# A change to a kernel

A Trainium2 kernel in Tile for eight cores. Each change is traced through the code before it is run; then its result is given, and at the end why.

## The inputs

From the reference program:

~~~python
kernel_name = 'mk_conv_preact_d2_conv_nhwc512_r2_6c1608'
~~~

The reference program's inputs, by name, type and shape, before any split over the cores:

~~~text
x: bfloat16 [8, 32, 32, 256]
L0_conv_qkv_w: bfloat16 [768, 256]
L0_conv_qkv_b: bfloat16 [768]
L0_conv_bias_table: bfloat16 [225, 16]
L1_conv_W: bfloat16 [256, 256]
L1_conv_b: bfloat16 [256]
~~~

## The kernel

This version passes the check below.

~~~python
import numpy as np
import ml_dtypes
from concourse import mybir
import concourse.bass as bass
from concourse.masks import make_identity
from concourse.replica_groups import get_cc_xor_peer_info
ALU = mybir.AluOpType
ACT = mybir.ActivationFunctionType
BF = mybir.dt.bfloat16
F32 = mybir.dt.float32
GROUP = [list(range(8))]
def input_shard_spec():
    return {"x": (None, "hbm", ("core_a", "core_b"), None)}
def _consts():
    sel = np.zeros((128, 128), np.float32)
    for j in range(64):
        for w in range(2):
            sel[(7 - j // 8) * 15 + 7 - j % 8, w * 64 + j] = 1.0
    gm = np.kron(np.eye(16), np.full((8, 8), 1.0 / 8192.0)).astype(np.float32)
    half = (np.arange(128) % 32 < 16).astype(np.float32)
    f = np.zeros((128, 132), np.float32)
    f[:, :128] = gm
    f[:, 128] = half
    f[:, 129] = 1.0 - half
    f[:, 130] = 1e-5
    mask = np.zeros((8, 128, 64), np.float32)
    for core in range(8):
        for w in range(2):
            wr, wc = 2 * (core % 2) + w, core // 2
            reg = np.zeros((8, 8))
            if wr == 3:
                reg[4:, :] += 2
            if wc == 3:
                reg[:, 4:] += 1
            reg = reg.reshape(64)
            mask[core, w * 64:(w + 1) * 64] = -100.0 * (reg[:, None] != reg[None, :])
    return sel.astype(ml_dtypes.bfloat16), f, mask.astype(ml_dtypes.bfloat16)
def kernel(tc, ins, outs):
    nc = tc.nc
    out = outs[0]
    x = ins["x"]
    qkv_w, qkv_b = ins["L0_conv_qkv_w"], ins["L0_conv_qkv_b"]
    btab, lw, lb = ins["L0_conv_bias_table"], ins["L1_conv_W"], ins["L1_conv_b"]
    sel_np, fc_np, mask_np = _consts()
    sel_d = nc.inline_tensor(sel_np, name="c_sel")
    fc_d = nc.inline_tensor(fc_np, name="c_f32")
    mask_d = nc.inline_tensor(mask_np, name="c_mask")
    units = [(t, 1) for t in range(8)]
    db = [nc.dram_tensor(f"db{u}", [n, 32, 32, 256], BF) for u, (_, n) in enumerate(units)]
    pid = nc.sync.partition_id()
    with (
        tc.sbuf_pool(name="const", bufs=1) as cp,
        tc.sbuf_pool(name="work", bufs=2) as wp,
        tc.psum_pool(name="spsum", bufs=1) as sp,
        tc.psum_pool(name="wpsum", bufs=4) as pp,
    ):
        nc.scalar.preload_act_table_set("natural_log_exp_and_others")
        xs = cp.tile([128, 8, 256], BF, name="xs")
        xr = x.rearrange("t r c d -> (r c) t d")
        nc.sync.dma_start(out=xs[:, 0:4, :], in_=xr[:, 0:4, :])
        nc.scalar.dma_start(out=xs[:, 4:8, :], in_=xr[:, 4:8, :])
        ones_t = cp.tile([128, 1], BF, name="ones_t")
        nc.gpsimd.memset(ones_t[:], 1.0)
        onesr = cp.tile([1, 128], BF, name="onesr")
        nc.gpsimd.memset(onesr[:], 1.0)
        ident = cp.tile([128, 128], BF, name="ident")
        make_identity(nc, ident[:])
        vx = [cp.tile([128, 2, 16, 17], BF, name=f"vx{i}") for i in range(2)]
        for v in vx:
            nc.gpsimd.memset(v[:, :, :, 16:17], 1.0)
        wraw = cp.tile([128, 6, 256], BF, name="wraw")
        nc.sync.dma_start(out=wraw[:], in_=qkv_w.rearrange("(a p) c -> p a c", p=128))
        fc = cp.tile([128, 132], F32, name="fc")
        nc.sync.dma_start(out=fc[:], in_=fc_d[:])
        sel = cp.tile([128, 128], BF, name="sel")
        nc.sync.dma_start(out=sel[:], in_=sel_d[:])
        mk = cp.tile([128, 64], BF, name="mk")
        nc.sync.dma_start(out=mk[:], in_=mask_d[bass.ds(pid, 1)].rearrange("a p f -> (a p) f"))
        qb = cp.tile([1, 256], BF, name="qb")
        nc.sync.dma_start(out=qb[:], in_=bass.AP(tensor=qkv_b[:].tensor, offset=0, ap=[[0, 1], [1, 256]]))
        vb = cp.tile([128, 256], BF, name="vb")
        lraw = cp.tile([128, 2, 256], BF, name="lraw")
        lbr = cp.tile([1, 256], BF, name="lbr")
        bg = cp.tile([113, 1024], BF, name="bg")
        gm, m_e, m_o, eps = fc[:, 0:128], fc[:, 128:129], fc[:, 129:130], fc[:, 130:131]
        x1 = [cp.tile([128, 2, 256], BF, name=f"x1_{p}") for p in range(4)]
        xT = [cp.tile([128, 8, 128], BF, name=f"xT{h}") for h in range(2)]
        wT = [cp.tile([128, 768], BF, name=f"wT{h}") for h in range(2)]
        lT = cp.tile([128, 2, 256], BF, name="lT")
        bm = cp.tile([128, 4, 4, 64], BF, name="bm")
        rz = cp.tile([128, 8, 16], F32, name="rz")
        qs = cp.tile([128, 2], F32, name="qs")
        qp = cp.tile([1, 256], BF, name="qp")
        gat1 = cp.tile([128, 8, 32], F32, name="gat1")
        gat2 = [cp.tile([128, 8, 8], F32, name=f"gat2_{p}") for p in range(4)]
        st = {}
        def bank(name, dt=F32):
            return pp.tile([128, 512 if dt == F32 else 1024], dt, name=name, tag="wk")
        def gs_reduce(key, gat, n):
            s = wp.tile([128, n], F32, name=f"s{n}")
            st["red", key] = nc.vector.tensor_reduce(out=s[:], in_=gat[:].rearrange("p r f -> p f r"), axis=mybir.AxisListType.X, op=ALU.add)
            st["s", key] = s
        def gs_mm(key, n):
            ps = bank("gs")
            nc.tensor.matmul(ps[:, 0:n], lhsT=gm, rhs=st["s", key][:], start=True, stop=True)
            st["gs", key] = ps
        def gs_var(key, n):
            n2, ps = n // 2, st["gs", key]
            m = wp.tile([128, n2], F32, name=f"m{n}")
            nc.vector.tensor_copy(m[:], ps[:, 0:n2])
            v = wp.tile([128, n2], F32, name=f"v{n}")
            nc.vector.tensor_tensor(out=v[:], in0=m[:], in1=m[:], op=ALU.mult)
            nc.vector.tensor_tensor(out=v[:], in0=ps[:, n2:n], in1=v[:], op=ALU.subtract)
            st["mv", key] = (m, v)
        def gs_rstd(key, n):
            m, v = st["mv", key]
            r = wp.tile([128, n // 2], F32, name=f"r{n}")
            nc.scalar.activation(out=v[:], in_=v[:], func=ACT.Ln, bias=eps)
            nc.scalar.activation(out=r[:], in_=v[:], func=ACT.Exp, scale=-0.5)
            st["r", key] = r
        def gs_shift(key, n):
            m, _ = st["mv", key]
            b = wp.tile([128, n // 2], F32, name=f"b{n}")
            nc.vector.scalar_tensor_tensor(out=b[:], in0=m[:], scalar=-1.0, in1=st["r", key][:], op0=ALU.mult, op1=ALU.mult)
            st["b", key] = b
        with tc.collective(
            replica_groups=GROUP,
            shared_outs=[d[:] for d in db] + [gat1[:]] + [g[:] for g in gat2],
            sems=13,
        ) as cc, tc.manual_schedule():
            sq = [cp.tile([128, n, 256], BF, name=f"sq{k}") for k, n in enumerate((4, 2, 2))]
            nc.vector.tensor_tensor(out=sq[0][:], in0=xs[:, 0:4, :], in1=xs[:, 0:4, :], op=ALU.mult)
            nc.vector.tensor_tensor(out=sq[1][:], in0=xs[:, 4:6, :], in1=xs[:, 4:6, :], op=ALU.mult)
            nc.scalar.activation(out=sq[2][:], in_=xs[:, 6:8, :], func=ACT.Square)
            stat1_ps = bank("stat1")
            xTp = [sp.tile([128, 1024], BF, name=f"xTp{h}", offset=2048 * h) for h in range(2)]
            wTp = [sp.tile([128, 1024], BF, name=f"wTp{h}", offset=4096 + 2048 * h) for h in range(2)]
            def stat1(s, k, t0, n, off):
                for t in range(t0, t0 + n):
                    for hf in range(2):
                        col = k * 16 + hf * 8 + t
                        nc.tensor.matmul(stat1_ps[:, col:col + 1], lhsT=s[:, t - off, hf * 128:(hf + 1) * 128], rhs=ones_t[:], start=True, stop=True)
            def xtr(hf, ts):
                for t in ts:
                    nc.tensor.transpose(xTp[hf][:, t * 128:(t + 1) * 128], xs[:, t, hf * 128:(hf + 1) * 128], ident[:])
            stat1(xs, 0, 0, 4, 0)
            xtr(0, range(4))
            stat1(sq[0], 1, 0, 4, 0)
            stat1(xs, 0, 4, 4, 0)
            stat1(sq[1], 1, 4, 2, 4)
            stat1(sq[2], 1, 6, 2, 6)
            st1 = cp.tile([128, 32], F32, name="st1")
            nc.vector.tensor_copy(st1[:], stat1_ps[:, 0:32])
            inc = cc.remote_dma_broadcast_einops(gat1[:], st1[:], remote_sem=cc.sems[0], repeat="R p f -> S p R f")
            cc.wait_inc(cc.sems[0], inc, acquire=[gat1[:]])
            bsrc = btab[:, :].tensor
            for lo, n in ((0, 112), (112, 1)):
                nc.gpsimd.dma_start(
                    out=bg[lo:lo + n, :].rearrange("p (a b) -> p a b", a=8),
                    in_=bass.AP(tensor=bsrc, offset=lo * 16, ap=[[16, n], [240, 8], [1, 128]]))
            nc.gpsimd.dma_start(out=vb[:], in_=bass.AP(tensor=qkv_b[:].tensor, offset=512, ap=[[0, 128], [1, 256]]))
            nc.gpsimd.dma_start(out=lraw[:], in_=lw.rearrange("(a p) c -> p a c", p=128))
            nc.gpsimd.dma_start(out=lbr[:], in_=bass.AP(tensor=lb[:].tensor, offset=0, ap=[[0, 1], [1, 256]]))
            def fill(n):
                ps = bank("fill")
                for _ in range(n):
                    nc.tensor.matmul(ps[:, 0:256], lhsT=ident[:], rhs=xs[:, 0, :], start=True, stop=True)
            def wtr(hf):
                for a in range(6):
                    c0 = (a // 2) * 256
                    if a < 4:
                        dst = wTp[hf][:, c0:c0 + 256].rearrange("p (tt g e) -> p g tt e", tt=2, g=4)[:, 2 * (a % 2):2 * (a % 2) + 2]
                        idn = ident[:].rearrange("p (g tt e) -> p g tt e", g=2, tt=2)
                    else:
                        dst = wTp[hf][:, a * 128:(a + 1) * 128]
                        idn = ident[:]
                    nc.tensor.transpose(dst, wraw[:, a, hf * 128:(hf + 1) * 128], idn)
            xtr(0, range(4, 8))
            nc.scalar.copy(xT[0][:], xTp[0][:].rearrange("p (t k) -> p t k", t=8))
            xtr(1, range(8))
            nc.vector.tensor_copy(xT[1][:], xTp[1][:].rearrange("p (t k) -> p t k", t=8))
            wtr(0)
            fill(4)
            nc.scalar.copy(wT[0][:, 256:768], wTp[0][:, 256:768])
            gs_reduce("g1", gat1, 32)
            gs_mm("g1", 32)
            gs_var("g1", 32)
            wtr(1)
            fill(6)
            gs_rstd("g1", 32)
            nc.vector.tensor_scalar(out=wT[0][:, 0:256], in0=wTp[0][:, 0:256], scalar1=0.25, scalar2=None, op0=ALU.mult)
            gs_shift("g1", 32)
            r1, b1 = st["r", "g1"], st["b", "g1"]
            def xn_stage(p, engs):
                xn = cp.tile([128, 2, 256], BF, name=f"xn{p}")
                st[p, "xn"] = xn
                for k, (hf, im) in enumerate(((0, 0), (1, 0), (0, 1), (1, 1))):
                    c = hf * 8 + 2 * p + im
                    o, i = xn[:, hf, im * 128:(im + 1) * 128], xT[hf][:, 2 * p + im, :]
                    if engs[k] == "A":
                        nc.scalar.activation(out=o, in_=i, func=ACT.Identity, scale=r1[:, c:c + 1], bias=b1[:, c:c + 1])
                    else:
                        e = nc.gpsimd if engs[k] == "P" else nc.vector
                        e.tensor_scalar(out=o, in0=i, scalar1=r1[:, c:c + 1], scalar2=b1[:, c:c + 1], op0=ALU.mult, op1=ALU.add)
            def proj(p, names="kq"):
                xn = st[p, "xn"]
                for nm in names:
                    base = 256 if nm == "k" else 0
                    dst = bank(nm)
                    st[p, nm + "ps"] = dst
                    for tt in range(2):
                        for hf in range(2):
                            w = wT[hf][:, base + tt * 128:base + (tt + 1) * 128]
                            nc.tensor.matmul(dst[:, tt * 256:(tt + 1) * 256], lhsT=w, rhs=xn[:, hf, :], start=(hf == 0), stop=(hf == 1))
            def proj_v(p):
                xn = st[p, "xn"]
                psv = bank("v")
                st[p, "vps"] = psv
                for im in range(2):
                    for hf in range(2):
                        nc.tensor.matmul(psv[:, im * 256:(im + 1) * 256], lhsT=xn[:, hf, im * 128:(im + 1) * 128], rhs=wT[hf][:, 512:768], start=(hf == 0), stop=(hf == 1))
            def evac_k(p):
                keo = wp.tile([128, 2, 512], BF, name="keo")
                st[p, "keo"] = keo
                for eo, m in enumerate((m_e, m_o)):
                    nc.scalar.activation(out=keo[:, eo, :], in_=st[p, "kps"][:], func=ACT.Copy, scale=m)
            def evac_q(p):
                q = wp.tile([128, 2, 256], BF, name="q")
                st[p, "q"] = q
                nc.vector.tensor_tensor(out=q[:], in0=st[p, "qps"][:].rearrange("p (a b) -> p a b", a=2), in1=qs[:, :, None].to_broadcast([128, 2, 256]), op=ALU.add)
            def evac_v(p):
                nc.vector.tensor_tensor(
                    out=vx[p % 2][:, :, :, 0:16], in0=st[p, "vps"][:].rearrange("p (a h d) -> p a h d", a=2, h=16),
                    in1=vb[:].rearrange("p (h d) -> p h d", h=16)[:, None].to_broadcast([128, 2, 16, 16]), op=ALU.add)
            def scores(p):
                sb = sp.tile([128, 4, 2, 4, 64], F32, name="sb", offset=0)
                st[p, "sb"] = sb
                keo, q = st[p, "keo"], st[p, "q"]
                for c in range(4):
                    for g in range(4):
                        nc.tensor.matmul(
                            sb[c * 32:(c + 1) * 32, g].rearrange("p a b c -> p a (b c)"), lhsT=ident[g * 32:(g + 1) * 32, g * 32:(g + 1) * 32],
                            rhs=bm[g * 32:(g + 1) * 32, c].rearrange("p h i -> p (h i)")[:, None, :].to_broadcast([32, 2, 256]),
                            start=True, stop=False, skip_group_check=True)
                for im in range(2):
                    for tt in range(2):
                        for eo in range(2):
                            for w in range(2):
                                for g in range(4):
                                    o = tt * 256 + im * 128 + w * 64
                                    nc.tensor.matmul(
                                        sb[w * 64:(w + 1) * 64, g, im, tt * 2 + eo, :],
                                        lhsT=keo[g * 32:(g + 1) * 32, eo, o:o + 64],
                                        rhs=q[g * 32:(g + 1) * 32, tt, im * 128 + w * 64:im * 128 + w * 64 + 64],
                                        start=False, stop=True, skip_group_check=True)
            def expo(p, im):
                at = wp.tile([128, 4, 4, 64], BF, name=f"at{im}")
                st[p, "at", im] = at
                nc.scalar.activation(out=at[:], in_=st[p, "sb"][:, :, im], func=ACT.Exp)
            def av_mm(p, ph):
                if ph == 0:
                    for im in range(2):
                        st[p, "av", im] = bank("av")
                for h in range(16):
                    for im in range(2):
                        w = ph ^ im
                        at = st[p, "at", im]
                        nc.tensor.matmul(
                            st[p, "av", im][w * 64:(w + 1) * 64, h * 17:h * 17 + 17],
                            lhsT=at[w * 64:(w + 1) * 64, h // 4, h % 4, :],
                            rhs=vx[p % 2][w * 64:(w + 1) * 64, im, h, :],
                            start=True, stop=True)
            def norm(p, im):
                t = 2 * p + im
                a3 = st[p, "av", im][:, 0:272].rearrange("p (h d) -> p h d", h=16)
                y = wp.tile([128, 256], BF, name="y")
                nc.vector.reciprocal(rz[:, t, :], a3[:, :, 16])
                nc.vector.tensor_tensor(out=y[:].rearrange("p (h d) -> p h d", h=16), in0=a3[:, :, 0:16], in1=rz[:, t, :, None].to_broadcast([128, 16, 16]), op=ALU.mult)
                nc.vector.tensor_tensor(out=x1[p][:, im, :], in0=y[:], in1=xs[:, t, :], op=ALU.add)
            def squares(p, eng):
                sq1 = wp.tile([128, 2, 256], BF, name="sq1")
                st[p, "sq1"] = sq1
                eng.tensor_tensor(out=sq1[:], in0=x1[p][:], in1=x1[p][:], op=ALU.mult)
            def stats2(p):
                ps = bank("st2p")
                for k, src in enumerate((x1[p], st[p, "sq1"])):
                    for im in range(2):
                        for hf in range(2):
                            c = k * 4 + hf * 2 + im
                            nc.tensor.matmul(ps[:, c:c + 1], lhsT=src[:, im, hf * 128:(hf + 1) * 128], rhs=ones_t[:], start=True, stop=True)
                st2 = wp.tile([128, 8], F32, name="st2")
                nc.vector.tensor_copy(st2[:], ps[:, 0:8])
                inc = cc.remote_dma_broadcast_einops(gat2[p][:], st2[:], remote_sem=cc.sems[1 + p], repeat="R p f -> S p R f")
                cc.wait_inc(cc.sems[1 + p], inc, acquire=[gat2[p][:]])
            def x1_tr(p):
                ps = bank("x1T", BF)
                st[p, "x1T"] = ps
                for im in range(2):
                    for hf in range(2):
                        j = hf * 2 + im
                        nc.tensor.transpose(ps[:, j * 128:(j + 1) * 128], x1[p][:, im, hf * 128:(hf + 1) * 128], ident[:])
            def x1_norm(p, im, engs):
                if im == 0:
                    st[p, "x1n"] = wp.tile([128, 2, 256], BF, name="x1n")
                x1n, r2, b2, x1T = st[p, "x1n"], st["r", p], st["b", p], st[p, "x1T"]
                for hf in range(2):
                    j = hf * 2 + im
                    o, i = x1n[:, hf, im * 128:(im + 1) * 128], x1T[:, j * 128:(j + 1) * 128]
                    if engs[hf] == "A":
                        nc.scalar.activation(out=o, in_=i, func=ACT.Identity, scale=r2[:, j:j + 1], bias=b2[:, j:j + 1])
                    else:
                        nc.vector.tensor_scalar(out=o, in0=i, scalar1=r2[:, j:j + 1], scalar2=b2[:, j:j + 1], op0=ALU.mult, op1=ALU.add)
            def linear(p, im):
                x1n = st[p, "x1n"]
                if im == 0:
                    st[p, "h"] = bank("h")
                h = st[p, "h"][:, im * 256:(im + 1) * 256]
                nc.tensor.matmul(h, lhsT=onesr[:], rhs=lbr[:], start=True, stop=False)
                for hf in range(2):
                    nc.tensor.matmul(h, lhsT=x1n[:, hf, im * 128:(im + 1) * 128], rhs=lT[:, hf, :], start=False, stop=(hf == 1))
            def send(unit, o):
                t0, n = units[unit]
                for arm in tc.SwitchCoreId(engines=[mybir.EngineType.Pool], n=128):
                    r = arm.logical % 8
                    pe = get_cc_xor_peer_info(arm.logical, r)
                    dst = db[unit][:, (r % 2) * 16:(r % 2) * 16 + 16, (r // 2) * 8:(r // 2) * 8 + 8, :].rearrange("n r c d -> r c n d")
                    cc.remote_dma(dst, o, remote_sem=cc.sems[5 + unit], pid=pe.peer_pid, routing_id=pe.peer_routing_id, dma_engine_mask=pe.peer_dma_mask)
                    if r == 0:
                        k = sum(bin(get_cc_xor_peer_info(arm.logical + k, k).peer_dma_mask).count("1") for k in range(8))
                        cc.wait_inc(cc.sems[5 + unit], k, acquire=[db[unit][:]])
            def store(t, after=None):
                d = nc.sync.dma_start(
                    out=out[t].rearrange("h w c -> (h w c)").rearrange("(a b) -> a b", a=64),
                    in_=db[t][0].rearrange("h w c -> (h w c)").rearrange("(a b) -> a b", a=64), cond=(pid == 0))
                if after is not None:
                    tc.add_manual_dep(
                        d.ins, after.ins.name, mybir.DependencyInfo(mybir.DependencyClass.Sync, mybir.DependencyReason.DATA),
                        reason="the statistics go ahead of the image")
            def lif(p, im):
                t = 2 * p + im
                h = st[p, "h"][:, im * 256:(im + 1) * 256]
                u = wp.tile([128, 256], F32, name=f"u{im}")
                st["u", t] = u
                if t == 0:
                    nc.vector.tensor_copy(u[:], h)
                else:
                    nc.vector.scalar_tensor_tensor(out=u[:], in0=st["v"][:], scalar=0.5, in1=h, op0=ALU.mult, op1=ALU.add)
                if t < 7:
                    v = wp.tile([128, 256], F32, name="vs")
                    nc.vector.scalar_tensor_tensor(out=v[:], in0=u[:], scalar=2.0, in1=u[:], op0=ALU.is_lt, op1=ALU.mult)
                    st["v"] = v
            def spike(p, im, eng):
                t = 2 * p + im
                u = st["u", t]
                o = wp.tile([128, 256], BF, name=f"o{im}")
                if eng is nc.gpsimd:
                    spk = wp.tile([128, 256], BF, name="spk")
                    eng.tensor_scalar(out=spk[:], in0=u[:], scalar1=2.0, scalar2=None, op0=ALU.is_ge)
                    eng.tensor_tensor(out=o[:], in0=spk[:], in1=x1[p][:, im, :], op=ALU.add)
                else:
                    eng.scalar_tensor_tensor(out=o[:], in0=u[:], scalar=2.0, in1=x1[p][:, im, :], op0=ALU.is_ge, op1=ALU.add)
                send(t, o[:])
            xn_stage(0, "ADDP")
            nc.scalar.copy(wT[1][:, 256:768], wTp[1][:, 256:768])
            nc.vector.tensor_scalar(out=wT[1][:, 0:256], in0=wTp[1][:, 0:256], scalar1=0.25, scalar2=None, op0=ALU.mult)
            for half in range(2):
                ps = bank("bsel")
                for cc_ in range(2):
                    c = half * 2 + cc_
                    for k in range(2):
                        for g in range(4):
                            o = ps[g * 32:(g + 1) * 32, cc_ * 256:(cc_ + 1) * 256]
                            if k == 0:
                                nc.tensor.matmul(o, lhsT=sel[0:113, c * 32:(c + 1) * 32], rhs=bg[:].rearrange("p (i g h) -> p i g h", g=4, h=4)[:, :, g, :], start=True, stop=False, skip_group_check=True)
                            else:
                                nc.tensor.matmul(o, lhsT=ident[:, c * 32:(c + 1) * 32], rhs=mk[:, :, None].to_broadcast([128, 64, 4]), start=False, stop=True, skip_group_check=True)
                o, i = bm[:, half * 2:half * 2 + 2].rearrange("p c h i -> p c i h"), ps[:].rearrange("p (c i h) -> p c i h", c=2, h=4)
                if half == 0:
                    nc.scalar.copy(o, i)
                else:
                    nc.vector.tensor_copy(o, i)
            nc.gpsimd.tensor_copy(qp[:].rearrange("p (tt g e) -> p g tt e", tt=2, g=4), qb[:].rearrange("p (g tt e) -> p g tt e", tt=2, g=4))
            for p in range(1, 4):
                xn_stage(p, "PPPP")
            proj(0)
            proj_v(0)
            ps = bank("qsp")
            for tt in range(2):
                nc.tensor.matmul(ps[:, tt:tt + 1], lhsT=qp[:, tt * 128:(tt + 1) * 128], rhs=onesr[:, 0:1], start=True, stop=True)
            nc.vector.tensor_scalar(out=qs[:], in0=ps[:, 0:2], scalar1=0.25, scalar2=None, op0=ALU.mult)
            evac_k(0)
            evac_q(0)
            evac_v(0)
            for i in range(4):
                a, b = i - 1, i - 2
                scores(i)
                expo(i, 0)
                expo(i, 1)
                if i < 3:
                    proj(i + 1, "k")
                    evac_k(i + 1)
                if a >= 0:
                    stats2(a)
                if i == 3:
                    spike(0, 1, nc.gpsimd)
                if i < 3:
                    proj(i + 1, "q")
                    evac_q(i + 1)
                if i < 3:
                    proj_v(i + 1)
                av_mm(i, 0)
                if a >= 0:
                    gs_reduce(a, gat2[a], 8)
                    gs_mm(a, 8)
                if a == 2:
                    store(0, st["red", 2])
                    store(1, st["red", 2])
                if i < 3:
                    evac_v(i + 1)
                if b >= 0:
                    linear(b, 0)
                    linear(b, 1)
                if i == 0:
                    ltp = bank("ltp", BF)
                    for hf in range(2):
                        for k in range(2):
                            nc.tensor.transpose(ltp[:, hf * 256 + k * 128:hf * 256 + (k + 1) * 128], lraw[:, k, hf * 128:(hf + 1) * 128], ident[:])
                    nc.vector.tensor_copy(lT[:], ltp[:, 0:512].rearrange("p (a b) -> p a b", a=2))
                if a >= 0:
                    gs_var(a, 8)
                    gs_rstd(a, 8)
                av_mm(i, 1)
                norm(i, 0)
                if a >= 0:
                    x1_tr(a)
                    gs_shift(a, 8)
                    x1_norm(a, 0, "AA")
                if b >= 0:
                    lif(b, 0)
                    spike(b, 0, nc.gpsimd)
                norm(i, 1)
                squares(i, nc.vector)
                if a >= 0:
                    x1_norm(a, 1, "DD")
                if b >= 0:
                    lif(b, 1)
            linear(2, 0)
            linear(2, 1)
            stats2(3)
            spike(1, 1, nc.gpsimd)
            lif(2, 0)
            spike(2, 0, nc.vector)
            x1_tr(3)
            gs_reduce(3, gat2[3], 8)
            for t in range(2, 4):
                store(t, st["red", 3])
            gs_mm(3, 8)
            gs_var(3, 8)
            gs_rstd(3, 8)
            lif(2, 1)
            gs_shift(3, 8)
            x1_norm(3, 0, "AD")
            linear(3, 0)
            x1_norm(3, 1, "AD")
            linear(3, 1)
            spike(2, 1, nc.vector)
            store(4)
            store(5)
            lif(3, 0)
            spike(3, 0, nc.vector)
            store(6)
            lif(3, 1)
            spike(3, 1, nc.vector)
            store(7)
~~~

## The check

Each version is built for the chip and then run in the instruction-level simulator with its race detector on. The run must end, and the outputs must be finite and agree with the reference within bounds. A version can fail by a data race, a semaphore race, a deadlock, NaN or inf, wrong values, a read of memory that it has not written, or a refusal by the build. The simulator fills memory that was never written with NaN and refuses most reads of bytes that still belong to an earlier tile. Tile gives a tile its slot at its first write; tiles of one tag take their slots in the order in which the code first writes them, while other ready work may be reordered; a deadlock over slots is found when the kernel is built. The race detector takes semaphore waits and drains, with what follows from them, as order. Queue order serves between TensorE's matmuls and transposes, except in the row-tile case below; on another engine it does not order a compute instruction's write after an earlier compute instruction's read, whatever the distance. It also counts as data races, when nothing orders them, two engines on one PSUM bank and 32-partition quadrant, reads included; two matmuls from different row tiles of one tiling mode into one bank and quadrant; and two Pool instructions in which different Q7 cores both read or both write the same 16 partitions, the cores being counted from each operand's start partition. A wait on an engine's compute instruction covers its earlier compute instructions. Most reads of SBUF or PSUM bytes last written under another tensor's name are refused, padding included.

## Change 1, to the kernel above

~~~diff
--- before.py
+++ after.py
@@ -52,7 +52,7 @@
         tc.sbuf_pool(name="const", bufs=1) as cp,
         tc.sbuf_pool(name="work", bufs=2) as wp,
         tc.psum_pool(name="spsum", bufs=1) as sp,
-        tc.psum_pool(name="wpsum", bufs=4) as pp,
+        tc.psum_pool(name="wpsum", bufs=1) as pp,
     ):
         nc.scalar.preload_act_table_set("natural_log_exp_and_others")
         xs = cp.tile([128, 8, 256], BF, name="xs")
@@ -83,6 +83,7 @@
         lbr = cp.tile([1, 256], BF, name="lbr")
         bg = cp.tile([113, 1024], BF, name="bg")
         gm, m_e, m_o, eps = fc[:, 0:128], fc[:, 128:129], fc[:, 129:130], fc[:, 130:131]
+        xv = [cp.tile([128, 2, 256], BF, name=f"xv{p}") for p in range(4)]
         x1 = [cp.tile([128, 2, 256], BF, name=f"x1_{p}") for p in range(4)]
         xT = [cp.tile([128, 8, 128], BF, name=f"xT{h}") for h in range(2)]
         wT = [cp.tile([128, 768], BF, name=f"wT{h}") for h in range(2)]
@@ -94,14 +95,19 @@
         gat1 = cp.tile([128, 8, 32], F32, name="gat1")
         gat2 = [cp.tile([128, 8, 8], F32, name=f"gat2_{p}") for p in range(4)]
         st = {}
-        def bank(name, dt=F32):
-            return pp.tile([128, 512 if dt == F32 else 1024], dt, name=name, tag="wk")
+        place = {"q": "X", "av0": "X", "stat1": "X", "st2p": "Y", "av1": "Y", "qsp": "Y", "gs": 1, "k": 0, "h": "Z", "x1T": "Z", "ltp": "Z", "bsel1": "Z"}
+        def bank(name, dt=F32, at=None):
+            at = place.get(name, "W") if at is None else at
+            shape = [128, 512 if dt == F32 else 1024]
+            if isinstance(at, int):
+                return sp.tile(shape, dt, name=f"{name}_{at}", offset=2048 * at)
+            return pp.tile(shape, dt, name=name, tag=at)
         def gs_reduce(key, gat, n):
             s = wp.tile([128, n], F32, name=f"s{n}")
             st["red", key] = nc.vector.tensor_reduce(out=s[:], in_=gat[:].rearrange("p r f -> p f r"), axis=mybir.AxisListType.X, op=ALU.add)
             st["s", key] = s
         def gs_mm(key, n):
-            ps = bank("gs")
+            ps = bank("gs", at="Y" if key == "g1" else None)
             nc.tensor.matmul(ps[:, 0:n], lhsT=gm, rhs=st["s", key][:], start=True, stop=True)
             st["gs", key] = ps
         def gs_var(key, n):
@@ -229,9 +235,9 @@
                 st[p, "q"] = q
                 nc.vector.tensor_tensor(out=q[:], in0=st[p, "qps"][:].rearrange("p (a b) -> p a b", a=2), in1=qs[:, :, None].to_broadcast([128, 2, 256]), op=ALU.add)
             def evac_v(p):
-                nc.vector.tensor_tensor(
-                    out=vx[p % 2][:, :, :, 0:16], in0=st[p, "vps"][:].rearrange("p (a h d) -> p a h d", a=2, h=16),
-                    in1=vb[:].rearrange("p (h d) -> p h d", h=16)[:, None].to_broadcast([128, 2, 16, 16]), op=ALU.add)
+                nc.scalar.copy(vx[p % 2][:, :, :, 0:16], st[p, "vps"][:].rearrange("p (a h d) -> p a h d", a=2, h=16))
+            def xv_stage(p):
+                nc.gpsimd.tensor_tensor(out=xv[p][:], in0=xs[:, 2 * p:2 * p + 2, :], in1=vb[:, None, :].to_broadcast([128, 2, 256]), op=ALU.add)
             def scores(p):
                 sb = sp.tile([128, 4, 2, 4, 64], F32, name="sb", offset=0)
                 st[p, "sb"] = sb
@@ -260,7 +266,7 @@
             def av_mm(p, ph):
                 if ph == 0:
                     for im in range(2):
-                        st[p, "av", im] = bank("av")
+                        st[p, "av", im] = bank(f"av{im}")
                 for h in range(16):
                     for im in range(2):
                         w = ph ^ im
@@ -270,13 +276,16 @@
                             lhsT=at[w * 64:(w + 1) * 64, h // 4, h % 4, :],
                             rhs=vx[p % 2][w * 64:(w + 1) * 64, im, h, :],
                             start=True, stop=True)
-            def norm(p, im):
-                t = 2 * p + im
-                a3 = st[p, "av", im][:, 0:272].rearrange("p (h d) -> p h d", h=16)
-                y = wp.tile([128, 256], BF, name="y")
-                nc.vector.reciprocal(rz[:, t, :], a3[:, :, 16])
-                nc.vector.tensor_tensor(out=y[:].rearrange("p (h d) -> p h d", h=16), in0=a3[:, :, 0:16], in1=rz[:, t, :, None].to_broadcast([128, 16, 16]), op=ALU.mult)
-                nc.vector.tensor_tensor(out=x1[p][:, im, :], in0=y[:], in1=xs[:, t, :], op=ALU.add)
+            def norm(p):
+                ims = range(2)
+                a3 = [st[p, "av", im][:, 0:272].rearrange("p (h d) -> p h d", h=16) for im in ims]
+                y = [wp.tile([128, 256], BF, name=f"y{im}") for im in ims]
+                for im in ims:
+                    nc.vector.reciprocal(rz[:, 2 * p + im, :], a3[im][:, :, 16])
+                for im in ims:
+                    nc.vector.tensor_tensor(out=y[im][:].rearrange("p (h d) -> p h d", h=16), in0=a3[im][:, :, 0:16], in1=rz[:, 2 * p + im, :, None].to_broadcast([128, 16, 16]), op=ALU.mult)
+                for im in ims:
+                    nc.vector.tensor_tensor(out=x1[p][:, im, :], in0=y[im][:], in1=xv[p][:, im, :], op=ALU.add)
             def squares(p, eng):
                 sq1 = wp.tile([128, 2, 256], BF, name="sq1")
                 st[p, "sq1"] = sq1
@@ -292,32 +301,33 @@
                 nc.vector.tensor_copy(st2[:], ps[:, 0:8])
                 inc = cc.remote_dma_broadcast_einops(gat2[p][:], st2[:], remote_sem=cc.sems[1 + p], repeat="R p f -> S p R f")
                 cc.wait_inc(cc.sems[1 + p], inc, acquire=[gat2[p][:]])
-            def x1_tr(p):
-                ps = bank("x1T", BF)
-                st[p, "x1T"] = ps
+            def x1_tr(p, split=False):
+                one = None if split else bank("x1T", BF)
                 for im in range(2):
+                    ps = bank("x1T", BF, at=im) if split else one
+                    st[p, "x1T", im] = ps
                     for hf in range(2):
                         j = hf * 2 + im
                         nc.tensor.transpose(ps[:, j * 128:(j + 1) * 128], x1[p][:, im, hf * 128:(hf + 1) * 128], ident[:])
             def x1_norm(p, im, engs):
                 if im == 0:
-                    st[p, "x1n"] = wp.tile([128, 2, 256], BF, name="x1n")
-                x1n, r2, b2, x1T = st[p, "x1n"], st["r", p], st["b", p], st[p, "x1T"]
+                    st[p, "x1n"] = wp.tile([128, 2, 2, 128], BF, name="x1n")
+                x1n, r2, b2, x1T = st[p, "x1n"], st["r", p], st["b", p], st[p, "x1T", im]
                 for hf in range(2):
                     j = hf * 2 + im
-                    o, i = x1n[:, hf, im * 128:(im + 1) * 128], x1T[:, j * 128:(j + 1) * 128]
+                    o, i = x1n[:, im, hf, :], x1T[:, j * 128:(j + 1) * 128]
                     if engs[hf] == "A":
                         nc.scalar.activation(out=o, in_=i, func=ACT.Identity, scale=r2[:, j:j + 1], bias=b2[:, j:j + 1])
                     else:
                         nc.vector.tensor_scalar(out=o, in0=i, scalar1=r2[:, j:j + 1], scalar2=b2[:, j:j + 1], op0=ALU.mult, op1=ALU.add)
-            def linear(p, im):
-                x1n = st[p, "x1n"]
-                if im == 0:
-                    st[p, "h"] = bank("h")
-                h = st[p, "h"][:, im * 256:(im + 1) * 256]
+            def linear(p, im, split=False):
+                if im == 0 or split:
+                    st[p, "hps"] = bank("h", at=2 + im if split else None)
+                h = st[p, "hps"][:, im * 256:(im + 1) * 256]
+                st[p, "h", im] = h
                 nc.tensor.matmul(h, lhsT=onesr[:], rhs=lbr[:], start=True, stop=False)
                 for hf in range(2):
-                    nc.tensor.matmul(h, lhsT=x1n[:, hf, im * 128:(im + 1) * 128], rhs=lT[:, hf, :], start=False, stop=(hf == 1))
+                    nc.tensor.matmul(h, lhsT=st[p, "x1n"][:, im, hf, :], rhs=lT[:, hf, :], start=False, stop=(hf == 1))
             def send(unit, o):
                 t0, n = units[unit]
                 for arm in tc.SwitchCoreId(engines=[mybir.EngineType.Pool], n=128):
@@ -338,7 +348,7 @@
                         reason="the statistics go ahead of the image")
             def lif(p, im):
                 t = 2 * p + im
-                h = st[p, "h"][:, im * 256:(im + 1) * 256]
+                h = st[p, "h", im]
                 u = wp.tile([128, 256], F32, name=f"u{im}")
                 st["u", t] = u
                 if t == 0:
@@ -364,7 +374,7 @@
             nc.scalar.copy(wT[1][:, 256:768], wTp[1][:, 256:768])
             nc.vector.tensor_scalar(out=wT[1][:, 0:256], in0=wTp[1][:, 0:256], scalar1=0.25, scalar2=None, op0=ALU.mult)
             for half in range(2):
-                ps = bank("bsel")
+                ps = bank(f"bsel{half}")
                 for cc_ in range(2):
                     c = half * 2 + cc_
                     for k in range(2):
@@ -382,6 +392,8 @@
             nc.gpsimd.tensor_copy(qp[:].rearrange("p (tt g e) -> p g tt e", tt=2, g=4), qb[:].rearrange("p (g tt e) -> p g tt e", tt=2, g=4))
             for p in range(1, 4):
                 xn_stage(p, "PPPP")
+                xv_stage(p - 1)
+            xv_stage(3)
             proj(0)
             proj_v(0)
             ps = bank("qsp")
@@ -397,76 +409,71 @@
                 expo(i, 0)
                 expo(i, 1)
                 if i < 3:
-                    proj(i + 1, "k")
-                    evac_k(i + 1)
+                    proj_v(i + 1)
+                    evac_v(i + 1)
+                    proj(i + 1, "q")
+                    evac_q(i + 1)
                 if a >= 0:
                     stats2(a)
-                if i == 3:
-                    spike(0, 1, nc.gpsimd)
-                if i < 3:
-                    proj(i + 1, "q")
-                    evac_q(i + 1)
-                if i < 3:
-                    proj_v(i + 1)
-                av_mm(i, 0)
-                if a >= 0:
-                    gs_reduce(a, gat2[a], 8)
-                    gs_mm(a, 8)
-                if a == 2:
-                    store(0, st["red", 2])
-                    store(1, st["red", 2])
-                if i < 3:
-                    evac_v(i + 1)
                 if b >= 0:
                     linear(b, 0)
                     linear(b, 1)
+                    lif(b, 0)
+                    spike(b, 0, nc.gpsimd)
                 if i == 0:
                     ltp = bank("ltp", BF)
                     for hf in range(2):
                         for k in range(2):
                             nc.tensor.transpose(ltp[:, hf * 256 + k * 128:hf * 256 + (k + 1) * 128], lraw[:, k, hf * 128:(hf + 1) * 128], ident[:])
                     nc.vector.tensor_copy(lT[:], ltp[:, 0:512].rearrange("p (a b) -> p a b", a=2))
+                av_mm(i, 0)
+                if i < 3:
+                    proj(i + 1, "k")
+                    evac_k(i + 1)
+                if a >= 0:
+                    gs_reduce(a, gat2[a], 8)
+                    gs_mm(a, 8)
+                    if a == 2:
+                        store(0, st["red", 2])
+                        store(1, st["red", 2])
+                if b >= 0:
+                    lif(b, 1)
+                    spike(b, 1, nc.gpsimd)
                 if a >= 0:
                     gs_var(a, 8)
                     gs_rstd(a, 8)
                 av_mm(i, 1)
-                norm(i, 0)
                 if a >= 0:
                     x1_tr(a)
                     gs_shift(a, 8)
                     x1_norm(a, 0, "AA")
-                if b >= 0:
-                    lif(b, 0)
-                    spike(b, 0, nc.gpsimd)
-                norm(i, 1)
+                    if i == 3:
+                        x1_norm(a, 1, "AA")
+                norm(i)
                 squares(i, nc.vector)
-                if a >= 0:
+                if 0 <= a < 2:
                     x1_norm(a, 1, "DD")
-                if b >= 0:
-                    lif(b, 1)
             linear(2, 0)
             linear(2, 1)
             stats2(3)
-            spike(1, 1, nc.gpsimd)
             lif(2, 0)
             spike(2, 0, nc.vector)
-            x1_tr(3)
+            x1_tr(3, split=True)
             gs_reduce(3, gat2[3], 8)
-            for t in range(2, 4):
+            for t in range(2, 5):
                 store(t, st["red", 3])
             gs_mm(3, 8)
             gs_var(3, 8)
             gs_rstd(3, 8)
             lif(2, 1)
             gs_shift(3, 8)
-            x1_norm(3, 0, "AD")
-            linear(3, 0)
-            x1_norm(3, 1, "AD")
-            linear(3, 1)
-            spike(2, 1, nc.vector)
-            store(4)
+            x1_norm(3, 0, "AA")
+            linear(3, 0, split=True)
+            x1_norm(3, 1, "DD")
+            linear(3, 1, split=True)
+            lif(3, 0)
+            spike(2, 1, nc.gpsimd)
             store(5)
-            lif(3, 0)
             spike(3, 0, nc.vector)
             store(6)
             lif(3, 1)
~~~

### Trace

1. The diff, in order.
- `wpsum` goes from `bufs=4` to `bufs=1`. New tiles `xv0..3` are bf16 [128,2,256].
- `bank` gets a map. Tag W takes fill, v and bsel0. X takes stat1, q and av0. Y takes qsp, st2p, av1 and the "g1" gs. Z takes bsel1, ltp, x1T and h. Integers are tiles of `sp` at `offset=2048 * at`: k at 0, other gs at 1.
- `evac_v` becomes a ScalarE copy without `vb`; `xv_stage` adds `vb` to `xs` on Pool.
- `norm(p)` handles both images and adds `xv`.
- `x1_tr` and `linear` get `split`: x1T at banks 0 and 1, h at banks 2 and 3.
- `x1n` becomes [128,2,2,128]; `lif` reads `st[p, "h", im]`.
- The loop and the tail are reordered, and `store(4)` moves up.

2. PSUM space. `sb` is 4·2·4·64 = 2048 fp32, or 8 KiB: banks 0-3. Tags W, X, Y, Z with one 2 KiB slot each take four more banks, total eight. It fits exactly. The SBUF growth is `xv`, 4 × 1 KiB per partition, plus one extra `y` tag of 2 × 512 B, which is small.

3. Is dropping `vb` from v exact? `vx[..., 16]` is 1, so column 16 of av is the sum z of the weights. The old result was sum(w(v+vb))/z = sum(wv)/z + vb. The new one adds `xv = xs + vb` afterwards. `vb[:, None, :]` broadcasts over the two images, and `xs[:, 2*p:2*p+2, :]` is the right pair. Only bf16 rounding moves. The Pool op has SBUF operands alone, all starting at partition 0, so each Q7 core keeps to its own partitions; `vb` is loaded by the earlier `nc.gpsimd.dma_start`. ScalarE may read PSUM and write SBUF. Closed.

4. Is `vx` overwritten early? `evac_v(i + 1)` now precedes `av_mm(i, ...)`. It writes `vx[(i+1)%2]`, while `av_mm(i)` reads `vx[i%2]`. The last readers of the written half are those of `av_mm(i-1)`, in the previous trip. Column 16 is not touched. Closed.

5. Tags before the loop, one slot each.
- W: both fills, bsel0 (read by `nc.scalar.copy(o, i)`), then v(0).
- X: stat1, read into `st1`, then q(0).
- Y: gs "g1", last read in `gs_var`, then qsp, read into `qs`.
- Z: bsel1, read by the vector copy.

Each last reader stands before the next tile's first write. k(0) is at offset 0 over `xTp[0]`, whose last read is the ScalarE copy into `xT[0]`, earlier in the code. `scores(0)` then takes banks 0-3 after `evac_k(0)` and after the `wTp` copies. No cycle.

6. Trip i=0. v(1) in W follows `evac_v(0)`. q(1) in X follows `evac_q(0)`, and `evac_q(1)` comes before av0(0) in X. ltp in Z follows bsel1 and is read at once. av1(0) in Y follows qsp. k(1) in bank 0 follows both `expo` reads of `sb`. `norm(0)` ends av0 and av1.

7. Trip i=2 (a=1, b=0). q(3) in X comes after `norm(1)`. st2p(1) in Y comes after `norm(1)` and is copied to `st2` before av1(2). h(0) in Z comes after `x1_norm(0, 1, "DD")` of trip 1; `lif(0,0)` and `lif(0,1)` both come before `x1_tr(1)` in Z. gs(1) in bank 1 comes after `expo(2, 1)` and is read by `gs_var`; `scores(3)` comes later. No tag is wanted while its holder waits on later work.

8. Trip i=3 (a=2, b=1). h(1) in Z is finished by `lif(1,1)` before `x1_tr(2)`. x1T(2) is read by both "AA" calls in the trip, so `if 0 <= a < 2` skips nothing needed. gs(2) in bank 1 is read by `gs_var(2, 8)`. At the end of the loop banks 0-3 have no further reader, and Z goes to h(2).

9. Tail, in code order. `x1_tr(3, split=True)` calls `bank("x1T", BF, at=im)`. For im=0 that is `sp` offset 0; for im=1 it is offset 2048, a tile [128,1024] bf16 of 2048 bytes, all of bank 1. Its readers are in `x1_norm(3, 1, "DD")`.

Then comes `gs_mm(3, 8)`. `bank("gs", at="Y" if key == "g1" else None)` with key 3 gives `None`, so `place["gs"]` is 1, and the tile `gs_1` is asked for at offset 2048 as well. When may that tile be first written? Its place is held by `x1T_1`, whose remaining readers are the two `tensor_scalar` of `x1_norm(3, 1)`. Those take `r2` and `b2` from `st["r", 3]` and `st["b", 3]`.

10. Following the chain: `x1_norm(3, 1)` needs `gs_rstd(3)` and `gs_shift(3)`. Those need `gs_var(3)`, which reads `st["gs", 3]`, the result of `gs_mm(3)`. `gs_mm(3)` needs bank 1, so it needs the release of `x1T_1`, which needs `x1_norm(3, 1)`. That is a closed cycle.

Could the order be turned, with gs first? The transposes are written first, and `x1_tr(3)` precedes `gs_mm(3)` on the same engine. Only a transpose put off until after `gs_var(3)` would escape, against the code's order under `tc.manual_schedule()`.

11. Could both tiles live in the bank? The bytes do not meet: x1T for im=1 uses j=1 and 3, bytes 256-511 and 768-1023, while gs uses fp32 columns 0-7, bytes 0-31. But they are two tiles over one 2 KiB range, and a tile's place is held until its last accessor. In trips 1-3 gs(a) met no such holder, since x1T was in Z.

12. The rest of the tail. h(3) at banks 2 and 3 follows only `sb`'s last readers. `lif(2, 1)` precedes `lif(3, 0)`, so `st["v"]` is right. `store(4)` follows `spike(2, 0)`, whose send precedes it. These close.

13. Weighing. The arithmetic, the four tags and the loop hold. The one fault is bank 1 in the tail: `gs_1` waits for `x1T_1`, and `x1T_1` cannot be released before `gs_1` is read. It does not depend on timing, so a slot deadlock found at the build is forecast. A pass remains only if overlapping offsets are tracked by bytes alone.

Verdict before the run: it deadlocks (chance of passing: 12 in 100).

### Result

The version deadlocked.

~~~text
concourse.bass_interp.DeadlockException: Deadlock detected!
Tile gs_1_1998 (needed by I-1999, InstMatmult from kernel.py::111) is waiting for a slot of tag 'offset=2048 bytes=2048 bufs=1 align_bytes=32' of pool 'spsum' (bufs=1); all of that tag's slots are held by x1T_1_1990.
If the tiles on a line above must be live at the same time, raise bufs= for their tag or give some of them another tag.
If tiles on the same bytes must be live at the same time, give one of them other bytes, for example with offset= or a larger ring window.
Core 0, ins I-2001, InstTensorCopy from kernel.py::116 deadlocked waiting for instruction I-1999, InstMatmult from kernel.py::111 to complete in instruction I-2001
Core 0, ins I-2003, InstTensorTensor from kernel.py::118 deadlocked waiting for instruction I-2001, InstTensorCopy from kernel.py::116 to complete in instruction I-2003
Core 0, ins I-2004, InstTensorTensor from kernel.py::119 deadlocked waiting for instruction I-1999, InstMatmult from kernel.py::111 to complete in instruction I-2004
Core 0, ins I-2004, InstTensorTensor from kernel.py::119 deadlocked waiting for instruction I-2003, InstTensorTensor from kernel.py::118 to complete in instruction I-2004
Core 0, ins I-2004, InstTensorTensor from kernel.py::119 deadlocked waiting for instruction I-2001, InstTensorCopy from kernel.py::116 to start in instruction I-2004
Core 0, ins I-2006, InstActivation from kernel.py::124 deadlocked waiting for instruction I-2004, InstTensorTensor from kernel.py::119 to complete in instruction I-2006
Core 0, ins I-2007, InstActivation from kernel.py::125 deadlocked waiting for instruction I-2006, InstActivation from kernel.py::124 to complete in instruction I-2007
Core 0, ins I-2009, InstTensorScalarPtr from kernel.py::357 deadlocked waiting for instruction I-2004, InstTensorTensor from kernel.py::119 to start in instruction I-2009
[cut]
~~~

## Trying a fix

Steps 9 and 10 found this cycle: `gs_1_1998`, needed by I-1999, waits at offset 2048 for `x1T_1_1990`, whose readers need that matmul's statistics. The last gs needs another bank; tag Y is free once `st2p` is copied to `st2`, and the split images stay.

~~~diff
--- before.py
+++ after.py
@@ -108,5 +108,5 @@
             st["s", key] = s
         def gs_mm(key, n):
-            ps = bank("gs", at="Y" if key == "g1" else None)
+            ps = bank("gs", at="Y" if key in ("g1", 3) else None)
             nc.tensor.matmul(ps[:, 0:n], lhsT=gm, rhs=st["s", key][:], start=True, stop=True)
             st["gs", key] = ps
~~~

In the tail, Y goes from av1(3), ended by `norm(3)`, to st2p(3), ended by the copy into `st2`, then to gs(3). That copy feeds the broadcast behind `gat2[3]`, so it must precede `gs_mm(3)` anyway. No bank is added, and bank 1 keeps only x1T_1. The remaining risk is a fault hidden behind the build's deadlock, in the reordered sends or the new Pool operations; the traced code shows none. Chance of passing: 87 in 100.

The patched version passed the check.

The pass confirms that moving gs(3) to tag Y removes the cycle, in the simulator and not on a chip. "The last gs needs another bank" is too strong: image 1's transpose could move instead, for instance to tag W, free once v(3) is copied. The patch cures the fault and gives up nothing of the change: gs(3) already waits, through `gat2[3]`, for the copy out of `st2p`.

## Why change 1 failed

Tiles placed by offset that overlap are first written in program order, each after the last use of the tiles written earlier on its bytes. The range counted is the whole tile, 2048 bytes here, as the message's slot line shows.

In the passing kernel the same order of `x1_tr(3)` before `gs_mm(3, 8)` was harmless, because both took slots of tag `wk` with `bufs=4`.

On a chip. The build stops while the instructions are being ordered, so no program exists and nothing reaches a chip.

The trace in hindsight. Steps 9 and 10 decided it.

Step 11's byte sums recount correctly: j = 1 and 3 take bytes 256-511 and 768-1023, gs bytes 0-31. Its doubt whether tiles whose used bytes do not meet may coexist in one range is settled by the message, which reports the whole slot as held.

Steps 7 and 8 hold for gs(1) and gs(2), and the patched version leaves the loop's gs tiles in bank 1. Step 3 holds as well: in `xv_stage` the output `xv[p]` and both inputs, `xs` and `vb`, start at partition 0, so each Q7 core keeps to its own partitions.

To carry over. When tiles are pinned to fixed offsets, check for each pair with overlapping ranges whether any use of the tile written first needs a value computed through the second, as here where the normalisation of the transposed image needs the statistics matmul placed in the same bank.
